# A change to a kernel

A Trainium2 kernel in raw Bass. Each change is traced through the code before it is run; then its result is given, and at the end why.

## The inputs

From the reference program:

~~~python
kernel_name = 'mk_gps_d2_gnn_r8_13fd0c'
~~~

The reference program's inputs, by name, type and shape:

~~~text
x: float32 [1250, 512]
src: int32 [21250]
dst: int32 [21250]
edge_attr_8: float32 [21250, 8]
L0_gnn_Wq: float32 [512, 512]
L0_gnn_bq: float32 [512]
L0_gnn_Wk: float32 [512, 512]
L0_gnn_bk: float32 [512]
L0_gnn_Wv: float32 [512, 512]
L0_gnn_bv: float32 [512]
L0_gnn_Wo: float32 [512, 512]
L0_gnn_bo: float32 [512]
L0_gnn_ln_att_g: float32 [512]
L0_gnn_ln_att_b: float32 [512]
L0_gnn_ln_ff_g: float32 [512]
L0_gnn_ln_ff_b: float32 [512]
L0_gnn_W1: float32 [1024, 512]
L0_gnn_b1: float32 [1024]
L0_gnn_W2: float32 [512, 1024]
L0_gnn_b2: float32 [512]
L0_mix_Wq: float32 [512, 512]
L0_mix_Wk: float32 [512, 512]
L0_mix_Wv: float32 [512, 512]
L0_mix_W1: float32 [512, 512]
L0_mix_W2: float32 [512, 512]
L0_ffn_W_f: float32 [1024, 512]
L0_ffn_b_f: float32 [512]
L0_ffn_W_i: float32 [1024, 512]
L0_ffn_b_i: float32 [512]
L0_ffn_W_c: float32 [1024, 512]
L0_ffn_b_c: float32 [512]
L0_ffn_W_o: float32 [1024, 512]
L0_ffn_b_o: float32 [512]
L1_gnn_W1: float32 [512, 256]
L1_gnn_b1: float32 [256]
L1_gnn_W2: float32 [256, 512]
L1_gnn_b2: float32 [512]
L1_mix_Wq: float32 [512, 512]
L1_mix_bq: float32 [512]
L1_mix_Wk: float32 [512, 512]
L1_mix_bk: float32 [512]
L1_mix_Wv: float32 [512, 512]
L1_mix_bv: float32 [512]
L1_mix_Wo: float32 [512, 512]
L1_mix_bo: float32 [512]
L1_ffn_Wr0: float32 [512, 4]
L1_ffn_W1_0: float32 [4, 512, 256]
L1_ffn_b1_0: float32 [4, 256]
L1_ffn_W2_0: float32 [4, 256, 512]
L1_ffn_b2_0: float32 [4, 512]
L1_ffn_Wr1: float32 [512, 8]
L1_ffn_W1_1: float32 [8, 512, 256]
L1_ffn_b1_1: float32 [8, 256]
L1_ffn_W2_1: float32 [8, 256, 512]
L1_ffn_b2_1: float32 [8, 512]
~~~

## The kernel

This version passes the check below. Parts that the changes do not touch are left out, as marked.

~~~python
from contextlib import ExitStack, contextmanager
import numpy as np
import concourse.bass as bass
from concourse import mybir
F32 = mybir.dt.float32
F16 = mybir.dt.float16
BF16 = mybir.dt.bfloat16
I32 = mybir.dt.int32
ALU = mybir.AluOpType
ACT = mybir.ActivationFunctionType
AX = mybir.AxisListType
RMAX = bass.bass_isa.ReduceOp.max
P = 128
N = 1250
E = 21250
C = 512
KC = C // P
RT = -(-N // P)
# ... lines 19 to 22 left out
HID = 1024
# ... lines 24 to 29 left out
GATES = 4
M16 = KC * GATES
Z_BITS = 20
SPREAD = 31
class Ctx:
    def __init__(self, nc):
        self.nc = nc
        self.chained = 0
        self.used = []
    @contextmanager
    def semaphore(self, name):
        handle = self.nc.alloc_semaphore(name=name)
        self.used.append(handle)
        yield handle
    def end_phase(self):
        self.nc.all_engine_barrier()
        self.nc.clear_and_free_semaphores(self.used)
        self.nc.all_engine_barrier()
        self.used = []
# ... lines 49 to 54 left out
def products(g, name, groups, evacuate, by="vector", loads=(), ring=4):
# ... lines 56 to 111 left out
def transposes(g, name, blocks, dst_of, dtype=F32, per_bank=4, by="vector"):
    nc = g.nc
    ident = g.ident if dtype == F32 else g.ident_bf
    m = blocks[0].shape[-1]
    batches = [blocks[i:i + per_bank] for i in range(0, len(blocks), per_bank)]
# ... lines 117 to 246 left out
def where(n):
    m, c = divmod(n, len(COLS))
    return m, slice(COLS[c][0], COLS[c][0] + COLS[c][1])
def tables(g, name, x, weights, biases, outs, relu=False, loads=()):
    nc = g.nc
    width = weights[0].shape[-1]
    jobs = [(i, r) for i in range(len(weights)) for r in range(RT)]
    with ExitStack() as ctx:
        bank = [ctx.enter_context(nc.psum_tensor(f"{name}_bank{i}", [P, 512], F32)) for i in range(4)]
# ... lines 256 to 262 left out
        def _(pe):
            for n, (i, r) in enumerate(jobs):
                if n >= 4:
                    pe.wait_ge(emptied, n - 3)
                for k in range(KC):
                    mm = pe.matmul(bank[n % 4][:, 0:width], x[:, k, r * P:(r + 1) * P], weights[i][:, k, :],
# ... lines 269 to 295 left out
        def sb(name, shape, dt=F32):
            return ctx.enter_context(nc.sbuf_tensor(name, shape, dt))
# ... lines 298 to 318 left out
        before = sb("before", [P, RT])
# ... lines 320 to 516 left out
        def sb(n, shape, dt=F32):
            return s0.enter_context(nc.sbuf_tensor(f"st_{n}", shape, dt))
        def sem(n):
            return s0.enter_context(g.semaphore(f"st_{n}"))
# ... lines 521 to 528 left out
        bank = [s0.enter_context(nc.psum_tensor(f"st_bank{i}", [P, 512], F32)) for i in range(2)] + mean[0:2]
# ... lines 530 to 723 left out
def scores_and_mix(g, table, s_table, sorted_e, lo, dst, tile_node, k_table, q_sb, score, x, xn, rows, feat, v, fold, qt):
# ... lines 725 to 735 left out
    with ExitStack() as s0:
        def sb(n, shape, dt=F32):
            return s0.enter_context(nc.sbuf_tensor(f"sm_{n}", shape, dt))
        def sem(n):
            return s0.enter_context(g.semaphore(f"sm_{n}"))
# ... lines 741 to 794 left out
        def _(pe):
# ... lines 796 to 823 left out
            def turn(i):
# ... lines 825 to 828 left out
            def spread_lo(u):
                if u * 4 % PT == 0:
                    turn(u * 4 // PT)
# ... lines 832 to 834 left out
                for t in range(4 * u, 4 * u + 4):
                    i, j = divmod(t, PT)
# ... lines 837 to 965 left out
def running_max(g, tag, score, start, peak, openness):
    nc = g.nc
    back = tag == "back"
    turn = (lambda ap: ap[:, ::-1]) if back else (lambda ap: ap)
    with ExitStack() as ctx:
        def sb(name, shape):
            return ctx.enter_context(nc.sbuf_tensor(f"{tag}_{name}", shape, F32))
# ... lines 973 to 990 left out
        shifted = turn(carry_t[:, :])
        on_vector(g, [
            lambda dve: dve.tensor_tensor_scan(state[:, :], turn(ends_t[:, 1, :]), turn(ends_t[:, 0, :]),
# ... lines 994 to 1010 left out
def segment_softmax_weights(g, sorted_e, score, table, s_table, p_table, room):
    nc = g.nc
    with ExitStack() as ctx:
        def sb(name, shape, dt=F32):
            return ctx.enter_context(nc.sbuf_tensor(name, shape, dt))
# ... lines 1016 to 1022 left out
        s_b, peak_f, peak_b = [
            room[:, :, :].rearrange("p k n -> p (k n)")[:, i * H * ST:(i + 1) * H * ST].rearrange("p (h t) -> p h t", h=H)
# ... lines 1025 to 1027 left out
        with g.semaphore("key_cleared") as cleared, g.semaphore("keys_in") as keys_in, nc.Block() as block:
# ... lines 1029 to 1072 left out
def attend(g, lo, dst, tile_node, v_table, p_table, weight, acc, loads):
# ... lines 1074 to 1078 left out
    W = C + H
    with ExitStack() as s0:
        def sb(n, shape, dt=F32):
            return s0.enter_context(nc.sbuf_tensor(f"at_{n}", shape, dt))
        def sem(n):
            return s0.enter_context(g.semaphore(f"at_{n}"))
# ... lines 1085 to 1088 left out
        passed, cleared, scaled, marked, squared = (sem("passed"), sem("cleared"), sem("scaled"), sem("marked"),
# ... lines 1090 to 1135 left out
        def _(dve):
            g.link(dve, dve.memset(acc[:, :], 0.0))
            dve.memset(one[:, :], 1.0)
            dve.tensor_scalar(minus_lo[:, :], lo[:, :], -1.0, None, ALU.mult).then_inc(cleared, 1)
            def scale(t):
# ... lines 1141 to 1145 left out
                dve.tensor_tensor(heads, heads, weight[:, t, 0:ON_DVE].unsqueeze(2).broadcast_to([P, ON_DVE, D]),
                                  ALU.mult).then_inc(scaled, 1)
            def add(t):
# ... lines 1149 to 1152 left out
                at = acc[:, bass.ds(node * W, W)]
                dve.tensor_tensor(at, at, banks[t % 4][:, 0:W], ALU.add).then_inc(added, 1)
# ... lines 1155 to 1162 left out
        def _(pe):
            for t in range(ST):
                i = t % R
                pe.wait_ge(scaled, t + 1)
# ... lines 1167 to 1172 left out
def kernel_body(nc, d, out):
    g = Ctx(nc)
    with ExitStack() as life:
        def sb(name, shape, dt=F32, scope=life):
            return scope.enter_context(nc.sbuf_tensor(name, shape, dt))
# ... lines 1178 to 1199 left out
        s_table = dram("s_table", (ST * P, H))
        p_table = dram("p_table", (ST * P, H))
        constants(g)
        scale = sb("l_scale", [P, 2])
        h_scale = sb("l_h_scale", [P, 2])
        edge = sb("edge", [P, ET, FIELDS])
        pos_i = sb("pos_i", [P, ET], I32)
        with ExitStack() as s0:
            tile_f = sb("tile_f", [1, ST], scope=s0)
            g.tile_numbers = sb("tile_numbers", [1, ST], scope=s0)
            tile_i = sb("tile_i", [1, ST], I32, scope=s0)
            with nc.Block() as block:
                @block.gpsimd
                def _(pool):
                    pool.iota(tile_i[:, :], pattern=[[1, ST]], base=0, channel_multiplier=0)
            on_vector(g, [lambda dve: dve.tensor_copy(g.tile_numbers[:, :], tile_i[:, :])])
            sort_edges(g, d["src"], d["dst"], d["attr"], d["src_by_tile"], table, tile_f, edge, pos_i)
            on_vector(g, [lambda dve: dve.tensor_copy(tile_node[:, :], tile_f[:, :])])
        x = sb("x", [P, KC, NP])
        xn = sb("xn", [P, KC, NP])
        g.end_phase()
        front = ExitStack()
        q_sb = sb("q_sb", [P, RT * C], scope=front)
        z, sq, feat = [sb(n, [P, KC, NP], scope=front) for n in ("z", "sq", "feat")]
        wh = sb("wh", [P, KC * GATES * C], scope=front)
        mix_rows = wh[:, 0:RT * C].rearrange("p (r c) -> p r c", r=RT)
        fold = wh[:, RT * C:RT * C + KC * C].rearrange("p (k n) -> p k n", k=KC)
        scatter_and_tables(g, d, edge, pos_i, table, x, xn, z, sq, feat, mix_rows, fold, wh, q_sb, [k_table, v_table],
                           scale, h_scale)
        g.end_phase()
        with ExitStack() as s0:
            sorted_e = sb("sorted_e", [P, ST, FIELDS], scope=s0)
            score = sb("score", [P, ST, H], scope=s0)
            scores_and_mix(g, table, s_table, sorted_e, lo_t, dst_t, tile_node, k_table, q_sb, score, x, xn,
                           mix_rows, feat, sq, fold, z)
            g.end_phase()
            segment_softmax_weights(g, sorted_e, score, table, s_table, p_table, feat)
        front.close()
        att = ExitStack()
        agg = sb("agg", [P, RT * (C + H)], scope=att)
        w1 = sb("w1", [P, KC, HID], scope=att)
        wo_w2 = sb("wo_w2", [P, HID // P * C], scope=att)
        columns = sb("columns", [P, 24 + M16], scope=att)
        late = sb("late", [P, KC * GATES * C], scope=att)
        flat = lambda w: w[:, :, :].rearrange("p k n -> p (k n)")
        with ExitStack() as s0:
            weight = sb("weight_t", [P, ST, H], scope=s0)
            attend(g, lo_t, dst_t, tile_node, v_table, p_table, weight, agg,
                   [(late[:, :], d["l_Wh"]), (wo_w2[:, 0:KC * C], d["g_Wo"]), (flat(w1), d["g_W1"]),
                    (columns[:, 0:4], d["g_bo"]), (columns[:, 4:12], d["g_b1"]), (columns[:, 12:16], d["g_b2"]),
                    (columns[:, 16:20], d["ln_ff_g"]), (columns[:, 20:24], d["ln_ff_b"]),
                    (columns[:, 24:24 + M16], d["l_b"])])
        g.end_phase()
        rows_and_lstm(g, d, x, xn, agg, wo_w2[:, :], w1, columns, late,
                      edge[:, :, :].rearrange("p t f -> p (t f)"), pos_i[:, :].bitcast(F32), scale, h_scale)
# ... lines 1255 to 1262 stand in the diff
def on_act(i):
    return (i < WO or i - LNF in (2, 3, 11, 12) or i - LNL in (2, 3)
            or (FF1 <= i < FF2 or i >= XIN) and i % 2 == 1)
def on_dve(i):
# ... lines 1267 to 1272 stand in the diff
def up_to(has, c, i):
    return c * sum(has(j) for j in range(STEPS)) + sum(has(j) for j in range(i + 1))
def rows_and_lstm(g, d, x, h, acc, wo_w2, w1, columns, late, spare_rows, spare_column, scale, h_scale):
    nc = g.nc
    with ExitStack() as s0:
        def sb(name, shape, dt=F32):
            return s0.enter_context(nc.sbuf_tensor(name, shape, dt))
        def sem(name):
            return s0.enter_context(g.semaphore(f"l_{name}"))
        xp = sb("l_xp", [P, 2, M16, W])
        w16 = sb("l_w16", [P, 2, KC, 4, 512], F16)
        in_scale = sb("l_in_scale", [P, 2, M16])
        hp = sb("l_hp", [P, 2, KC, 2 * SPREAD], F16)
        z = sb("l_z", [P, 2, 8])
        th = sb("l_th", [P, KC, GATES + 1])
        terms = sb("l_terms", [P, KC, 2])
        go = sb("l_go", [P, KC])
        tc = sb("l_tc", [P, KC])
        full = sb("l_full", [P, 2, KC])
        half_h = sb("l_half_h", [P, 2])
        b1_half = sb("l_b1_half", [P, HID // P])
        wh = late[:, :].rearrange("p (k m n) -> p k m n", k=KC, m=M16)
# ... lines 1295 to 1304 stand in the diff
        def scratch(c):
            room = xp[:, c % 2, :, :].rearrange("p m n -> p (m n)").rearrange("p (k n) -> p k n", n=W)
            return room[:, 0:8], room[:, 8:12], room[:, 12:16]
        banks = [[s0.enter_context(nc.psum_tensor(f"l_bank{i}{q}", [P, 512], F32)) for q in range(2)]
                 for i in range(2)]
        spare = s0.enter_context(nc.psum_tensor("l_spare", [P, 512], F32))
        row_bank = [s0.enter_context(nc.psum_tensor(f"l_row_bank{i}", [P, 512], F32)) for i in range(2)]
        stat = s0.enter_context(nc.psum_tensor("l_stat", [P, 512], F32))
        def pair(name):
            return [sem(f"{name}{q}") for q in range(2)]
        s_gates, s_turned, s_sum, s_tanh, s_terms, s_open, s_cell, s_tcell, s_full, s_h = [
            pair(n) for n in ("gates", "turned", "sum", "tanh", "terms", "open", "cell", "tcell", "full", "h")]
# ... lines 1317 to 1323 stand in the diff
            eng.wait_ge(row_pe, up_to(on_pe, c, i))
        def wait_act(eng, c, i):
            eng.wait_ge(row_act, up_to(on_act, c, i))
        def wait_dve(eng, c, i):
            eng.wait_ge(row_dve, up_to(on_dve, c, i))
        def packing(k, gate_n):
            v = wh[:, k, :, :].rearrange("p a n -> p (a n)").rearrange(
                "p (a q r) -> p a q r", q=GATES, r=32)[:, :, gate_n, :]
            o = w16[:, :, k, :, :].rearrange("p a j (b q r) -> p a (j b) q r", q=GATES, r=32)[:, :, :, gate_n, :]
            return v, o, scale[:, 0:1] if gate_n < 3 else scale[:, 1:2]
        @block.sync
# ... lines 1335 to 1344 stand in the diff
                            wait_pe(sp, *used[p])
                            at = (u * KC + 2 * p) * P
                            sp.dma_start(piece[:, p, :, :].rearrange("p k n -> p (k n)"),
# ... lines 1348 to 1355 stand in the diff
            def evicted(c, stage):
                return up_to(on_act, c, stage - 1) if stage in (FF1, XIN) else up_to(on_dve, c, stage)
            def unit(c, stage, u, p, src):
                if p == 0:
                    if stage == WO:
                        wait_act(pe, c, WO - 1)
                    elif stage == FF1:
                        wait_act(pe, c, LNF + 12)
                    elif stage == FF2:
                        wait_act(pe, c, FF1 + 15)
                    else:
# ... lines 1367 to 1374 stand in the diff
                    elif u >= 2:
                        pe.wait_ge(by, u - 1 + evicted(c, stage))
                bank = row_bank[0 if c > 0 else u % 2]
# ... lines 1378 to 1384 stand in the diff
                if c > 0 and i > 0:
                    wait_act(pe, c, i - 1)
# ... lines 1387 to 1394 stand in the diff
                for k in two:
                    mm = pe.matmul(bank, g.mean[:, :], src[:, k, :], start=k == 0, stop=k == KC - 1)
                mm.then_inc(row_pe, 1)
            def norm_step(c, i):
                hid, feat, sq = scratch(c)
                j = i - LNF if i < FF1 else i - LNL
                src = x2 if i < FF1 else x[:, :, c * W:(c + 1) * W]
                if j < 2:
                    wait_dve(pe, c, WO + 4 * j + 3 if i < FF1 else FF2 + 11 + 4 * j)
                    average(stat[:, 0:W], src, (2 * j, 2 * j + 1))
                else:
                    wait_act(pe, c, i - 1)
                    if j == 3:
                        wait_dve(pe, c, i - 1)
                    average(stat[:, W:2 * W], sq, (2 * j - 6, 2 * j - 5))
            def source(c, stage, second=False):
                hid, feat, sq = scratch(c)
                if stage == XIN:
# ... lines 1413 to 1419 stand in the diff
                    for u in range(units):
                        if stage == FF2 and u % KC == 0:
                            wait_dve(pe, 0, FF2 if u else FF1 + 8)
                        for p in range(2):
                            unit(0, stage, u, p, source(0, stage, u >= KC))
                    if units == 0:
                        for i in range(stage, stage + 5):
                            if on_pe(i):
                                norm_step(0, i)
            def rows(par, q, k, first=False, signal=None):
                for half in range(2):
                    for v in range(2):
                        for j in range(4):
                            mm = pe.matmul(banks[par][q][32 * j:32 * j + 32, 0:128],
                                           hp[:, par, k, 30 - 30 * v:62 - 30 * v],
                                           w16[:, half, k, j, 256 * q + 128 * v:256 * q + 128 * v + 128],
                                           start=first and half == 0 and v == 0,
                                           stop=k == KC - 1 and half == 1 and v == 1)
                if signal is not None:
                    mm.then_inc(signal, 1)
            def unread(k):
                for j in range(4):
                    pe.matmul(spare[32 * j:32 * j + 2, 0:512], w16[:, 0, k, j, 0:2], w16[:, 0, k, j, :],
                              start=True, stop=True)
            def step(t, par, busy=False, bare=False):
                pe.wait_ge(s_h[0], t + 1)
                rows(par, 0, 0, first=True)
                rows(par, 0, 1)
                rows(par, 1, 0, first=True)
                pe.wait_ge(s_h[1], t + 1)
                rows(par, 0, 2)
                rows(par, 0, 3, signal=s_gates[0])
                rows(par, 1, 1)
                rows(par, 1, 2)
                rows(par, 1, 3, signal=s_gates[1])
                for k in range(0 if bare else 1 if busy else 3):
                    unread(k)
            def steps_with_units(c, stage, start, end):
                a = (c - 1) * W + stage
                src = source(c, stage, start >= KC)
                with pe.Fori(start, end, 1) as u:
                    for p in range(2):
                        step(u * 2 + (a + p), p, busy=True)
                        unit(c, stage, u, p, src)
            def steps_with_norm(c, stage):
                a = (c - 1) * W
                end = FF1 if stage == LNF else XIN
                plain = stage + 5 + (stage + 5) % 2
                for i in range(stage, plain):
                    step(a + i, i % 2, bare=on_pe(i))
                    if on_pe(i):
                        norm_step(c, i)
                with pe.Fori(a + plain, a + end, 2) as t:
                    step(t, 0)
                    step(t + 1, 1)
            first_rows()
            pe.wait_ge(s_packed, M16)
            for c in range(1, CHUNKS):
# ... lines 1478 to 1484 stand in the diff
                    turn_block(c, i)
                steps_with_units(c, WO, 0, KC)
                steps_with_norm(c, LNF)
                steps_with_units(c, FF1, 0, 2 * KC)
                wait_dve(pe, c, FF1 + 8)
                steps_with_units(c, FF2, 0, KC)
                wait_dve(pe, c, FF2)
                steps_with_units(c, FF2, KC, 2 * KC)
                steps_with_norm(c, LNL)
                steps_with_units(c, XIN, 0, M16)
                with pe.Fori(a + STEPS, a + W - 2, 2) as t:
                    step(t, 0)
                    step(t + 1, 1)
            for t in range(a + W - 2, a + W):
                step(t, t % 2)
            with pe.Fori(a + W, N, 2) as t:
                step(t, 0)
                step(t + 1, 1)
        @block.scalar
        def _(act):
            def rows_step(c, i):
                hid, feat, sq = scratch(c)
                cs = slice(c * W, (c + 1) * W)
                if i < WO:
                    wait_pe(act, c, i)
                    act.activation(feat[:, i, :], row_bank[0 if c > 0 else i % 2][:, 0:W],
                                   ACT.Copy).then_inc(row_act, 1)
                elif i < FF1 or LNL <= i < XIN:
                    j = i - LNF if i < FF1 else i - LNL
                    to = feat if i < FF1 else h[:, :, cs]
                    if j in (2, 3):
                        wait_dve(act, c, i - 1)
                        act.activation(sq[:, 2 * j - 4:2 * j - 2, :], to[:, 2 * j - 4:2 * j - 2, :],
                                       ACT.Square).then_inc(row_act, 1)
                    else:
                        wait_dve(act, c, i - 1)
                        for k in (2 * j - 22, 2 * j - 21):
                            ins = act.activation(feat[:, k, :], feat[:, k, :], ACT.Identity, scale=gain[:, k:k + 1],
                                                 bias=shift[:, k:k + 1])
                        ins.then_inc(row_act, 1)
                elif i < FF2:
                    m = (i - FF1) // 2
                    wait_pe(act, c, i)
                    if m == 0:
                        act.wait_ge(s_scaled, 1)
                    if m >= 2:
                        wait_dve(act, c, FF1 + 2 * (m - 2) + 2)
                    bank = row_bank[0 if c > 0 else m % 2]
                    act.activation(gate[:, m % 2, :], bank[:, 0:W], ACT.Tanh, scale=0.5, bias=b1_half[:, m:m + 1])
                    act.activation(hid[:, m, :], bank[:, 0:W], ACT.Identity, scale=0.5,
                                   bias=b1_half[:, m:m + 1]).then_inc(row_act, 1)
                else:
                    m = (i - XIN) // 2
                    wait_pe(act, c, i)
                    act.activation(xp[:, c % 2, m, :], row_bank[0 if c > 0 else m % 2][:, 0:W], ACT.Identity,
                                   scale=in_scale[:, 0, m:m + 1], bias=in_scale[:, 1, m:m + 1]).then_inc(row_act, 1)
            def lay_input(row, par):
                act.activation(turn[:, par, :, :, 0:34:33].rearrange("p q g v -> p q v g"),
                               row.rearrange("p (g q v) a -> p (a q) v g", g=GATES, q=2),
                               ACT.Copy).then_inc(s_input, 1)
            def input_of(t):
                c, r = divmod(t, W)
                return xp[:, c % 2, :, r:r + 1]
            def step(t, par, row, c=0, i=None):
                for q in range(2):
                    act.wait_ge(s_sum[q], t + 1)
                    act.activation(th[:, 2 * q:2 * q + 2, 1:],
                                   z[:, q, :].rearrange("p (j m) -> p j m", m=GATES), ACT.Tanh,
                                   scale=2.0 ** -Z_BITS).then_inc(s_tanh[q], 1)
                for q in range(2):
                    act.wait_ge(s_cell[q], t + 1)
                    act.activation(tc[:, 2 * q:2 * q + 2], th[:, 2 * q:2 * q + 2, 0], ACT.Tanh,
                                   scale=0.5).then_inc(s_tcell[q], 1)
                lay_input(row, 1 - par)
                act.wait_ge(s_full[1], t + 1)
                column = slice(t, t + 1) if isinstance(t, int) else bass.ds(t, 1)
                act.activation(h[:, :, column].rearrange("p j a -> p (j a)"), full[:, par, :],
                               ACT.Copy).then_inc(s_kept, 1)
                if i is not None and on_act(i):
                    rows_step(c, i)
            act.preload_act_table(ACT.Tanh)
# ... lines 1566 to 1573 stand in the diff
            lay_input(input_of(0), 0)
            for c in range(1, CHUNKS):
                a = (c - 1) * W
                for t in range(a - 2 if a else 0, a):
                    if t == a - 1:
                        wait_act(act, c - 1, STEPS - 1)
                    step(t, t % 2, input_of(t + 1))
                for i in range(STEPS):
                    step(a + i, i % 2, input_of(a + i + 1), c, i)
                with act.Fori(a + STEPS, a + W - 2, 2) as t:
                    step(t, 0, xp[:, (c - 1) % 2, :, bass.ds(t + (1 - a), 1)])
                    step(t + 1, 1, xp[:, (c - 1) % 2, :, bass.ds(t + (2 - a), 1)])
            wait_act(act, CHUNKS - 1, STEPS - 1)
            for t in range(a + W - 2, a + W):
                step(t, t % 2, input_of(t + 1))
            a = a + W
            with act.Fori(a, N, 2) as t:
                step(t, 0, xp[:, (CHUNKS - 1) % 2, :, bass.ds(t + (1 - a), 1)])
                step(t + 1, 1, xp[:, (CHUNKS - 1) % 2, :, bass.ds(t + (2 - a), 1)])
        @block.vector
        def _(dve):
            def rows_step(c, i):
                hid, feat, sq = scratch(c)
                cs = slice(c * W, (c + 1) * W)
                if i < LNF:
                    m = (i - WO) // 2
                    wait_pe(dve, c, i)
                    dve.scalar_tensor_tensor(x2[:, m, :], row_bank[0 if c > 0 else m % 2][:, 0:W], bo[:, m:m + 1], h[:, m, cs],
                                             ALU.add, ALU.add).then_inc(row_dve, 1)
                elif i < FF1 or LNL <= i < XIN:
                    j = i - LNF if i < FF1 else i - LNL
                    src, to = (x2, feat) if i < FF1 else (x[:, :, cs], h[:, :, cs])
                    if j in (1, 2):
                        two = slice(2 * j - 2, 2 * j)
                        if j == 1:
                            wait_pe(dve, c, i)
                            wait_dve(dve, c, i - 1)
                        dve.tensor_tensor(to[:, two, :], src[:, two, :],
                                          stat[:, 0:W].unsqueeze(1).broadcast_to([P, 2, W]),
                                          ALU.subtract).then_inc(row_dve, 1)
                    elif j == 4:
                        wait_pe(dve, c, i)
                        g.link(dve, dve.tensor_scalar(rstd, stat[:, W:2 * W], EPS, None, ALU.add))
                        dve.tensor_scalar(gate[:, 1, :].bitcast(I32), rstd.bitcast(I32), 1, None,
                                          ALU.logical_shift_right).then_inc(row_dve, 1)
                    elif j < 10:
                        root, part = gate[:, 0, :], gate[:, 1, :]
                        wait_dve(dve, c, i - 1)
                        if j == 5:
                            g.link(dve, dve.tensor_scalar(root.bitcast(I32), part.bitcast(I32), -1.0, float(0x5f3759df),
                                                          ALU.mult, ALU.add))
                        for n in ((0,), (1, 2), (0, 1), (2, 0), (1, 2))[j - 5]:
                            if n == 0:
                                ins = dve.tensor_tensor(part, root, rstd, ALU.mult)
                            elif n == 1:
                                ins = dve.scalar_tensor_tensor(part, part, -0.5, root, ALU.mult, ALU.mult)
# ... lines 1630 to 1640 left out
                elif i <= FF2 and i % 2 == 0:
                    m = (i - FF1) // 2 - 1
# ... lines 1643 to 1645 left out
                elif i < FF2:
                    k = (i - FF1 - 3) // 2
                    dve.tensor_tensor(x[:, k, cs], x[:, k, cs], x2[:, k, :], ALU.add).then_inc(row_dve, 1)
                else:
                    u = (i - FF2) // 2
# ... lines 1651 to 1653 left out
                    if u < KC:
                        if u == 0:
                            wait_dve(dve, c, FF2)
# ... lines 1657 to 1661 left out
            def divide(r):
                dve.tensor_tensor(blocks[:, r, 0:C].rearrange("p (h e) -> p h e", h=H),
                                  blocks[:, r, 0:C].rearrange("p (h e) -> p h e", h=H),
                                  denom[:, 0, r, :].unsqueeze(2).broadcast_to([P, H, D]),
                                  ALU.mult).then_inc(s_divided, 1)
            def to_columns(t, par, q):
                dve.wait_ge(s_gates[q], t + 1)
                if q == 0:
                    dve.wait_ge(s_input, t + 1)
                dve.transpose(turn[:, par, q, :, 1:33],
                              banks[par][q][:, 0:128].rearrange("p (m r) -> p m r", r=32)).then_inc(s_turned[q], 1)
            def add_up(t, par, q):
                dve.wait_ge(s_turned[q], t + 1)
                three = turn[:, par, q, :, :].rearrange("p g (v e) -> p v g e", e=SPREAD)[:, :, :, 0:3]
                dve.tensor_reduce(z[:, q, :].rearrange("p (v g) -> p v g", g=GATES), three, AX.X,
                                  ALU.add).then_inc(s_sum[q], 1)
            def cell_terms(t, q):
                two = slice(2 * q, 2 * q + 2)
                dve.wait_ge(s_tanh[q], t + 1)
                dve.scalar_tensor_tensor(terms[:, two, :], th[:, two, 1:3], 1.0, th[:, two, 0:GATES + 1:GATES],
                                         ALU.add, ALU.mult).then_inc(s_terms[q], 1)
            def open_gate(t, q):
                two = slice(2 * q, 2 * q + 2)
                dve.scalar_tensor_tensor(go[:, two], th[:, two, 3], 1.0, half_h[:, :], ALU.add,
                                         ALU.mult).then_inc(s_open[q], 1)
            def cell_sum(t, q):
                two = slice(2 * q, 2 * q + 2)
                dve.wait_ge(s_terms[q], t + 1)
                dve.scalar_tensor_tensor(th[:, two, 0], terms[:, two, 0], 0.5, terms[:, two, 1], ALU.mult,
                                         ALU.add).then_inc(s_cell[q], 1)
            def high(t, par, q):
                two = slice(2 * q, 2 * q + 2)
                dve.wait_ge(s_tcell[q], t + 1)
                dve.wait_ge(s_open[q], t + 1)
                dve.tensor_tensor(hp[:, 1 - par, two, 30], go[:, two], tc[:, two], ALU.mult)
                dve.tensor_tensor(full[:, par, two], go[:, two], tc[:, two], ALU.mult).then_inc(s_full[q], 1)
            def low(t, par, q):
                two = slice(2 * q, 2 * q + 2)
                dve.wait_ge(s_full[q], t + 1)
                dve.tensor_tensor(hp[:, 1 - par, two, 31], full[:, par, two], hp[:, 1 - par, two, 30],
                                  ALU.subtract).then_inc(s_h[q], 1)
            def step(t, par, c=0, i=None):
                to_columns(t, par, 0)
                add_up(t, par, 0)
                to_columns(t, par, 1)
                cell_terms(t, 0)
                open_gate(t, 0)
                add_up(t, par, 1)
                cell_sum(t, 0)
                cell_terms(t, 1)
                high(t, par, 0)
                cell_sum(t, 1)
                low(t, par, 0)
                open_gate(t, 1)
                high(t, par, 1)
                low(t, par, 1)
                if i is not None and on_dve(i):
                    rows_step(c, i)
# ... lines 1720 to 1727 stand in the diff
            dve.tensor_scalar(b1_half[:, :], b1, 0.5, None, ALU.mult).then_inc(s_scaled, 1)
# ... lines 1729 to 1740 stand in the diff
            for u in range(2):
                g.link(dve, dve.tensor_copy(half_h[:, u:u + 1], h_scale[:, 0:1]))
            g.link(dve, dve.memset(th[:, :, :], 0.0))
            dve.memset(turn[:, :, :, :, :], 0.0).then_inc(s_clean, 1)
            g.link(dve, dve.memset(hp[:, 1, :, :], 0.0))
            dve.memset(hp[:, 0, 0:2, :], 0.0).then_inc(s_h[0], 1)
            dve.memset(hp[:, 0, 2:4, :], 0.0).then_inc(s_h[1], 1)
            for c in range(1, CHUNKS):
                a = (c - 1) * W
                for t in range(a - 2 if a else 0, a):
                    step(t, t % 2)
                for i in range(STEPS):
                    step(a + i, i % 2, c, i)
                with dve.Fori(a + STEPS, a + W - 2, 2) as t:
                    step(t, 0)
                    step(t + 1, 1)
            for t in range(a + W - 2, a + W):
                step(t, t % 2)
            with dve.Fori(a + W, N, 2) as t:
                step(t, 0)
                step(t + 1, 1)
            dve.wait_ge(s_h[1], N + 1)
            dve.wait_ge(s_kept, N)
            dve.scalar_tensor_tensor(x[:, :, 0:N], h[:, :, 0:N], h_scale[:, 1:2], x[:, :, 0:N], ALU.mult, ALU.add)
SLOTS = 8
def layer_1(g, d, x, xn, lo_t, dst_t, tile_node, r_table, chosen_0, chosen_1, out):
    nc = g.nc
    flat = lambda w: w[:, :, :].rearrange("p k n -> p (k n)")
    W = 257
    with ExitStack() as s0:
        def sb(name, shape, dt=F32, scope=s0):
            return scope.enter_context(nc.sbuf_tensor(name, shape, dt))
        w1 = sb("c_w1", [P, KC, 256])
        b1 = sb("c_b1", [P, 256])
        w2 = sb("c_w2", [P, 2, C])
        b2 = sb("c_b2", [1, C])
        r = sb("c_r", [P, RT, 256])
        acc = sb("c_acc", [P, RT * W])[:, :]
        wq, wk, wv = [sb(f"a_w{n}", [P, KC, C]) for n in "qkv"]
        bk, bv = sb("a_bk", [P, C]), sb("a_bv", [P, C])
        bq, bo = sb("a_bq", [P, KC]), sb("a_bo", [P, KC])
        q, k, v = sb("a_q", [P, KC, NP]), sb("a_k", [P, RT, C]), sb("a_v", [P, RT, C])
        kv, ks = sb("a_kv", [P, KC, P]), sb("a_ks", [P, KC, P])
        layer_norm(g, "ln1", x, xn, sq=feature_major(v[:, :, :].rearrange("p r c -> p (r c)")),
                   loads=[(flat(w1), d["c_W1"]), (b1[:, :], d["c_b1"].partition_broadcast(P)),
                          (flat(w2), d["c_W2"]), (b2[:, :], d["c_b2"])]
                   + [(flat(w), d[f"a_W{n}"]) for w, n in ((wq, "q"), (wk, "k"), (wv, "v"))]
                   + [(bk[:, :], d["a_bk"].partition_broadcast(P)), (bv[:, :], d["a_bv"].partition_broadcast(P)),
                      (bq[:, :], d["a_bq"]), (bo[:, :], d["a_bo"])])
        with ExitStack() as s1:
            graph_and_attention(g, d, s1, x, xn, lo_t, dst_t, tile_node, r_table, w1, b1, r, acc, wq, wk, wv, bk, bv,
                                bq, bo, q, k, v, kv, ks)
        rt = k[:, :, :].rearrange("p r c -> p (r c)")[:, 0:2 * NP].rearrange("p (k n) -> p k n", k=2)
        edges_t = v[0:1, :, :].rearrange("p r c -> p (r c)")[:, 0:NP]
        a3 = acc.rearrange("p (r w) -> p r w", w=W)
        on_vector(g, [lambda dve: dve.tensor_tensor(r[:, :, :], r[:, :, :], a3[:, :, 0:256], ALU.add),
# ... lines 1797 to 1816 left out
def graph_and_attention(g, d, s0, x, xn, lo_t, dst_t, tile_node, r_table, w1, b1, r, acc, wq, wk, wv, bk, bv, bq, bo,
                        q, k, v, kv, ks):
    nc = g.nc
    W = 257
# ... lines 1821 to 1826 left out
    def sb(n, shape, dt=F32):
        return s0.enter_context(nc.sbuf_tensor(f"ga_{n}", shape, dt))
    def sem(n):
        return s0.enter_context(g.semaphore(f"ga_{n}"))
# ... lines 1831 to 1879 left out
    def _(pe):
# ... lines 1881 to 1887 left out
        def attention(n):
# ... lines 1889 to 1909 left out
            elif n < F0:
                i, over = divmod(n - O0, 2)
# ... lines 1912 to 1924 left out
        for i in range(RT):
            if i >= 4:
                pe.wait_ge(r_added, i - 3)
            for c in range(KC):
                mm = pe.matmul(tile_bank[i % 4][:, 0:256], xn[:, c, i * P:(i + 1) * P], w1[:, c, :], start=(c == 0),
# ... lines 1930 to 1964 left out
    def _(dve):
# ... lines 1966 to 1970 left out
        def add(t):
# ... lines 1972 to 1975 left out
            at = acc[:, bass.ds(node * W, W)]
            dve.tensor_tensor(at, at, tile_bank[t % 4][:, 0:W], ALU.add).then_inc(added, 1)
# ... lines 1978 to 1986 left out
        def attention(n):
# ... lines 1988 to 1999 left out
            elif O0 <= n < F0:
                i, over = divmod(n - O0, 2)
# ... lines 2002 to 2020 left out
        g.link(dve, dve.memset(acc[:, :], 0.0))
# ... lines 2022 to 2048 left out
def expert_tiles(g, scope, level, n_e):
    def sb(name, shape):
        return scope.enter_context(g.nc.sbuf_tensor(f"e{level}_{name}", shape, F32))
    F = 256 // P
    return (sb("wr", [P, KC, n_e]), sb("w1", [P, n_e, KC, 256]), sb("w2", [P, n_e, F, C]), sb("b1", [P, n_e * F]),
            sb("b2", [n_e, C]))
def expert_loads(d, level, tiles):
    wr, w1, w2, b1, b2 = tiles
    return [(wr[:, :, :].rearrange("p k n -> p (k n)"), d[f"e_Wr{level}"]),
            (w1[:, :, :, :].rearrange("p e k n -> p (e k n)"), d[f"e_W1_{level}"]),
            (w2[:, :, :, :].rearrange("p e k n -> p (e k n)"), d[f"e_W2_{level}"]),
            (b1[:, :], d[f"e_b1_{level}"]), (b2[:, :], d[f"e_b2_{level}"])]
def experts(g, level, n_e, src, tiles, chosen_d, dst, next_loads=(), x=None, out=None):
    nc = g.nc
    F = 256 // P
    wr, w1, w2, b1, b2 = tiles
    with ExitStack() as s0:
        def sb(name, shape, dt=F32):
            return s0.enter_context(nc.sbuf_tensor(f"e{level}_{name}", shape, dt))
# ... lines 2068 to 2135 left out
        sem = {n: s0.enter_context(g.semaphore(f"e{level}_{n}")) for n in
               ("turned", "shares_in", "sent", "hidden", "relu", "weighed", "summed", "stored",
                "next", "out")}
# ... lines 2139 to 2165 left out
        def _(pe):
            def first_layer(n):
# ... lines 2168 to 2170 left out
                for f in range(F):
                    for k in range(KC):
                        mm = pe.matmul(h_bank[n % 2][f][:, 0:w], w1[:, e, k, f * P:(f + 1) * P], src[:, k, a:a + w],
# ... lines 2174 to 2234 left out
def kernel(**inputs):
# ... lines 2236 to 2269 left out
    L["l_Wx"] = by_unit(np.concatenate([a[f"L0_ffn_W_{n}"][:C] for n in order], 1))
    L["l_Wh"] = weight(np.stack([a[f"L0_ffn_W_{n}"][C:].reshape(C, KC, 4, 32) for n in order], 3)
                       .transpose(0, 2, 1, 3, 4).reshape(C, -1))
    L["l_b"] = np.stack([a[f"L0_ffn_b_{n}"].reshape(KC, P) for n in order], 0).reshape(M16, P).T
# ... lines 2274 to 2295 left out
~~~

## The check

Each version is built for the chip and then run in the instruction-level simulator with its race detector on. The run must end, and the outputs must be finite and agree with the reference within bounds. A version can fail by a data race, a semaphore race, a deadlock, NaN or inf, wrong values, a read of memory that it has not written, or a refusal by the build. The simulator fills memory that was never written with NaN and refuses most reads of bytes that still belong to an earlier tile.

## Change 1, to the kernel above

~~~diff
--- before.py
+++ after.py
@@ -1255,8 +1255,9 @@
         att.close()
         g.end_phase()
         layer_1(g, d, x, xn, lo_t, dst_t, tile_node, r_table, chosen_0, chosen_1, out)
-W = 256
-CHUNKS = RT * P // W
+W = 128
+PER = W // P
+CHUNKS = RT // PER
 TURN, WO, LNF, FF1, FF2, LNL, XIN, STEPS = 0, 4, 12, 26, 42, 58, 70, 102
 def on_pe(i):
     return i < LNF or FF1 <= i < LNL or i >= XIN or i - LNF in (0, 1, 3, 4) or i - LNL in (0, 1, 3, 4)
@@ -1267,6 +1268,8 @@
     return (WO <= i < LNF and i % 2 == 1 or i - LNF in (1, 2, *range(4, 12)) or i - LNL in (1, 2, *range(4, 12))
             or FF1 + 2 <= i <= FF2 and (i % 2 == 0 or i - FF1 in (3, 5, 7, 9)) or FF2 <= i < LNL and i % 2 == 1)
 UNITS = ((WO, KC), (FF1, 2 * KC), (FF2, 2 * KC), (XIN, M16))
+PACK_AT = (*range(FF2, FF2 + 12, 2), *range(XIN, XIN + 30, 3))
+HALF_WX = KC * HID
 SOURCE = {WO: "g_Wo", FF1: "g_W1", FF2: "g_W2", XIN: "l_Wx"}
 def loads_of(c, stage):
     return (c - 1) * sum(n for _, n in UNITS) + sum(n for s, n in UNITS if s < stage)
@@ -1295,10 +1298,17 @@
         bo, b1, b2 = columns[:, 0:4], columns[:, 4:12], columns[:, 12:16]
         gain, shift, bias = columns[:, 16:20], columns[:, 20:24], columns[:, 24:24 + M16]
         blocks = acc[:, :].rearrange("p (r w) -> p r w", r=RT)
-        turn = acc[:, 0:16 * 2 * SPREAD].rearrange("p (a q g e) -> p a q g e", a=2, q=2, g=GATES)
+        turn = sb("l_turn", [P, 16 * 2 * SPREAD]).rearrange("p (a q g e) -> p a q g e", a=2, q=2, g=GATES)
         denom = spare_column[:, 0:2 * RT * H].rearrange("p (a r h) -> p a r h", a=2, r=RT)
-        weights = {WO: wo_w2, FF1: w1[:, :, :].rearrange("p k n -> p (k n)"), FF2: wo_w2, XIN: late[:, :]}
-        piece = weights[FF1][:, 0:4 * P].rearrange("p (a k n) -> p a k n", a=2, k=2)
+        w1_flat = w1[:, :, :].rearrange("p k n -> p (k n)")
+        def weights(stage, u, k):
+            at = (u * KC + k) * P
+            if stage == XIN:
+                room, at = (w1_flat, at) if at < HALF_WX else (wo_w2, at - HALF_WX)
+            else:
+                room = w1_flat if stage == FF1 else wo_w2
+            return room[:, at:at + P]
+        piece = w1_flat[:, 0:4 * P].rearrange("p (a k n) -> p a k n", a=2, k=2)
         x2 = spare_rows[:, 0:KC * W].rearrange("p (k n) -> p k n", k=KC)
         rstd = spare_rows[:, KC * W:(KC + 1) * W]
         gate = spare_rows[:, (KC + 1) * W:(KC + 3) * W].rearrange("p (b n) -> p b n", b=2)
@@ -1317,7 +1327,7 @@
         s_kept, s_input, s_clean = sem("kept"), sem("input"), sem("clean")
         row_pe, row_act, row_dve = sem("row_pe"), sem("row_act"), sem("row_dve")
         s_divided, s_high, s_packed, s_scaled, wx_in, w2_in = (sem("divided"), sem("high"), sem("packed"),
-                                                        sem("scaled"), sem("wx_in"), sem("w2_in"))
+                                                        sem("scaled"), pair("wx_in"), sem("w2_in"))
         piece_in = pair("piece_in")
         block = s0.enter_context(nc.Block(no_gpsimd_drain=True))
         def wait_pe(eng, c, i):
@@ -1335,10 +1345,12 @@
         def _(sp):
             wait_pe(sp, 0, LNF - 1)
             sp.dma_start(wo_w2, d["g_W2"]).then_inc(w2_in, 16)
-            sp.wait_ge(s_packed, M16)
-            sp.dma_start(late[:, :], d["l_Wx"]).then_inc(wx_in, 16)
+            wait_pe(sp, 0, FF2 - 1)
+            sp.dma_start(w1_flat, d["l_Wx"][:, 0:HALF_WX]).then_inc(wx_in[0], 16)
+            wait_pe(sp, 0, LNL - 1)
+            sp.dma_start(wo_w2, d["l_Wx"][:, HALF_WX:]).then_inc(wx_in[1], 16)
             for c in range(1, CHUNKS):
-                used = [(c - 1, STEPS - 2 + p if c > 1 else FF2 - 1) for p in range(2)]
+                used = [(c - 1, STEPS - 2 + p if c > 1 else XIN + M16 - 1) for p in range(2)]
                 for stage, units in UNITS:
                     for u in range(units):
                         for p in range(2):
@@ -1348,8 +1360,8 @@
                                          d[SOURCE[stage]][:, at:at + 2 * P]).then_inc(piece_in[p], 16)
                             used[p] = (c, stage + 2 * u + p)
             sp.wait_ge(w2_in, 16)
-            sp.wait_ge(wx_in, 16)
             for p in range(2):
+                sp.wait_ge(wx_in[p], 16)
                 sp.wait_ge(piece_in[p], 16 * loads_of(CHUNKS, WO))
         @block.tensor
         def _(pe):
@@ -1367,8 +1379,8 @@
                         wait_dve(pe, c, LNL + 11)
                     if c == 0 and stage == FF2:
                         pe.wait_ge(w2_in, 16)
-                    if c == 0 and stage == XIN:
-                        pe.wait_ge(wx_in, 16)
+                    if c == 0 and stage == XIN and u % (M16 // 2) == 0:
+                        pe.wait_ge(wx_in[u // (M16 // 2)], 16)
                     by = row_act if stage in (FF1, XIN) else row_dve
                     if c > 0:
                         pe.wait_ge(by, u + evicted(c, stage))
@@ -1378,7 +1390,7 @@
                 if c > 0:
                     pe.wait_ge(piece_in[p], u * 16 + 16 * (loads_of(c, stage) + 1))
                 for k in (2 * p, 2 * p + 1):
-                    w = piece[:, p, k % 2, :] if c > 0 else weights[stage][:, (u * KC + k) * P:(u * KC + k + 1) * P]
+                    w = piece[:, p, k % 2, :] if c > 0 else weights(stage, u, k)
                     mm = pe.matmul(bank[:, 0:W], w, src[:, k, :], start=k == 0, stop=k == KC - 1)
                 mm.then_inc(row_pe, 1)
             def turn_block(c, i):
@@ -1387,8 +1399,8 @@
                 elif i >= 2:
                     wait_act(pe, c, i - 2)
                 bank = row_bank[0 if c > 0 else i % 2]
-                for r in range(2):
-                    mm = pe.transpose(bank[:, r * P:(r + 1) * P], blocks[:, 2 * c + r, i * P:(i + 1) * P],
+                for r in range(PER):
+                    mm = pe.transpose(bank[:, r * P:(r + 1) * P], blocks[:, PER * c + r, i * P:(i + 1) * P],
                                       g.ident[:, :])
                 mm.then_inc(row_pe, 1)
             def average(bank, src, two):
@@ -1413,7 +1425,7 @@
                     return h[:, :, c * W:(c + 1) * W]
                 return feat if stage in (WO, FF1) else hid[:, KC:, :] if second else hid[:, 0:KC, :]
             def first_rows():
-                pe.wait_ge(s_divided, 2)
+                pe.wait_ge(s_divided, PER)
                 for i in range(WO):
                     turn_block(0, i)
                 for stage, units in ((WO, KC), (LNF, 0), (FF1, 2 * KC), (FF2, 2 * KC), (LNL, 0), (XIN, M16)):
@@ -1478,7 +1490,7 @@
                 a = (c - 1) * W
                 for t in range(a - 2 if a else 0, a):
                     step(t, t % 2)
-                pe.wait_ge(s_divided, 2 * c + 2)
+                pe.wait_ge(s_divided, PER * (c + 1))
                 wait_act(pe, c - 1, STEPS - 1)
                 for i in range(WO):
                     step(a + i, i % 2, bare=True)
@@ -1566,8 +1578,8 @@
             for i in range(STEPS):
                 if on_act(i):
                     rows_step(0, i)
-                if WO <= i < WO + M16:
-                    v, o, s = packing(*divmod(i - WO, GATES))
+                if i in PACK_AT:
+                    v, o, s = packing(*divmod(PACK_AT.index(i), GATES))
                     act.activation(o[:, 0], v, ACT.Copy, scale=s).then_inc(s_high, 1)
             wait_act(act, 0, STEPS - 1)
             act.wait_ge(s_clean, 1)
@@ -1720,8 +1732,8 @@
             g.link(dve, dve.tensor_scalar(denom[:, 1, :, :], blocks[:, :, C:], 0.0, None, ALU.is_equal))
             g.link(dve, dve.tensor_tensor(denom[:, 0, :, :], blocks[:, :, C:], denom[:, 1, :, :], ALU.add))
             g.link(dve, dve.reciprocal(denom[:, 0, :, :], denom[:, 0, :, :]))
-            divide(0)
-            divide(1)
+            for r in range(PER):
+                divide(r)
             g.link(dve, dve.memset(in_scale[:, 0, :], 2.0 ** (Z_BITS - 1)))
             g.link(dve, dve.memset(in_scale[:, 0, 3 * KC:], 2.0 ** Z_BITS))
             dve.tensor_tensor(in_scale[:, 1, :], bias, in_scale[:, 0, :], ALU.mult)
@@ -1729,12 +1741,12 @@
             for i in range(STEPS):
                 if on_dve(i):
                     rows_step(0, i)
-                if WO <= i < WO + M16:
-                    v, o, s = packing(*divmod(i - WO, GATES))
-                    dve.wait_ge(s_high, i - WO + 1)
+                if i in PACK_AT:
+                    v, o, s = packing(*divmod(PACK_AT.index(i), GATES))
+                    dve.wait_ge(s_high, PACK_AT.index(i) + 1)
                     dve.scalar_tensor_tensor(o[:, 1], v, s, o[:, 0], ALU.mult, ALU.subtract).then_inc(s_packed, 1)
-                if FF2 + 4 <= i < FF2 + 4 + RT - 2:
-                    divide(i - FF2 - 2)
+                if XIN + 1 <= i < XIN + 1 + 3 * (RT - PER) and (i - XIN - 1) % 3 == 0:
+                    divide(PER + (i - XIN - 1) // 3)
             for par in range(2):
                 for q in range(2):
                     dve.memset(banks[par][q][:, :], 0.0)
~~~

### Trace

1. Hunks in order.
- `W` 256→128, with `PER = 1` and `CHUNKS = 10`. This resizes `l_xp`, the scratch, `x2`, `rstd`, `gate`, the `stat` halves and every `a = (c - 1) * W`.
- `PACK_AT` and `HALF_WX` are new.
- `turn` leaves `acc` for its own tile `l_turn`. `weights` becomes a function that puts `l_Wx` in `w1` and `wo_w2`.
- `wx_in` becomes a pair.
- Sync: two half loads of `l_Wx`, a new `used` start value, and final waits on both semaphores.
- PE: waits on `wx_in[u // 8]`, fetches weights by call, and uses PER in `turn_block` and in the `s_divided` waits.
- ACT and DVE: packing moves to `PACK_AT`. `divide` runs once up front and nine times from XIN + 1.

2. Chunk arithmetic. KC = 4, M16 = 16, RT = 10. CHUNKS = 10, and 10 * 128 = 1280 columns, the same span as 5 * 256. Does the row work fit in a chunk? STEPS = 102, and the following loop runs from a + 102 to a + 126, which is 12 trips of two. Steps a + 126 and a + 127 come from the next chunk's prologue, or from the tail. For c = 9, a = 1024: the tail gives 1150 and 1151, then `Fori(a + W, N, 2)` runs 1152..1249. All starts are even, so parity 0 then 1 holds, and PE, ACT and DVE share these ranges. Every t from 0 to 1249 occurs once.

3. Input reads on ACT. In the unrolled part `input_of(a+i+1)` reaches a + 102, which is column 102 of chunk c-1. The Fori reads up to `t + (2 - a)` with t = a + 124, column 126. Step a + 126 reads column 127, and step a + 127 reads column 0 of the next chunk, after `wait_act(act, c - 1, STEPS - 1)`. In the last loop a = 1152, t = 1248 reads column 98, below 128, in chunk 9's half (parity 1). In bounds.

4. Scratch against inputs. `scratch(c)` regroups 16 * 128 elements as 16 rows of 128: 8 hid, 4 feat, 4 sq. Can chunk c's scratch overwrite an input still to be read? Half c % 2 last serves column 127 of chunk c-2, read by ACT in step a - 2. ACT's own first feat write comes two steps later, after its step a - 1 waited for `s_sum`, which DVE raises only behind its wait for the `s_input` of that lay_input. DVE's hid writes come after its step waits `s_input` at t + 1, and that count includes the older lay_input. Closed.

5. `stat`: columns 0:128 and 128:256 of one bank. Two groups share the bank. The `has_written` clear covers the whole bank on the written quadrants, by the Trainium skill's PSUM page, so interleaved groups would break. Order on PE is j = 0, 1 (group one, complete) and then j = 3, 4 (group two). The first group is never continued after the second starts, so its data stay.

6. `turn`. The old place, `acc[:, 0:992]`, covered blocks 0 and most of 1. With PER = 1 block 1 is needed after the memset, so separation matters, and it is done. 16 * 62 = 992 splits into 2*2*4*62. The writer before first use is `dve.memset(turn...)` with `s_clean`, which ACT awaits before `lay_input(input_of(0), 0)`; DVE's own first use waits for `s_input` behind that. Space: `l_turn` adds 3968 bytes while `l_xp` shrinks from 32768 to 16384, so the sum falls. One form is new: `.rearrange` directly on what `sb` returns, where the other printed lines slice first. Whether the tensor handle carries that method is not settled by a printed line. It remains a small doubt.

7. `weights`. XIN: at = (u*4+k)*128. u = 0 gives 0; u = 7, k = 3 gives 3968, ending at 4096 in `w1_flat` (KC * HID = 4096). u = 8 gives 4096 → 0 in `wo_w2`; u = 15, k = 3 ends at 4096 of its 8 * 512 = 4096. FF1 and FF2 have 8 units, ending at 4096; WO has 4, ending at 2048. The unit order of `l_Wx` is the one the piece loads also use.

8. Half loads. Does the first overwrite FF1 weights in use? `wait_pe(sp, 0, FF2 - 1)` counts all sixteen FF1 increments (i = 26..41), each on the matmul itself, and the Trainium skill's TensorE page says matmuls complete in program order. The second load waits for LNL - 1 = 57, the last FF2 matmul. PE had waited `w2_in` before FF2, so the g_W2 load precedes the new load of `wo_w2`. PE waits `wx_in[0]` at u = 0 and `wx_in[1]` at u = 8. Each semaphore has one DMA of 16, so no mixed increments can meet a wait.

9. `piece` lies in `w1_flat[:, 0:512]`. Chunk 1's first loads wait for XIN + 15, which is u = 7, p = 1, the last reader of `w1`. PE's `wx_in[0]` wait before that orders the two DMA writes. Later `used` values are (c, stage + 2u + p) as before. Per chunk 36 loads per p; the final count is 9 * 36 * 16 = 5184 per semaphore, matching `loads_of(CHUNKS, WO)` = 324.

10. Packing. `range(42, 54, 2)` gives six and `range(70, 100, 3)` gives 70..97, ten: 16 in all, all below 102. `late` is no longer overwritten, so late packing is safe. The DVE wait is index + 1 against ACT's one increment each; in each engine the entry follows the row step of the same i. Is there a cycle at i = 42? ACT needs DVE only up to i = 38 for FF1's last unit, then packs; DVE at 42 needs ACT's earlier rows and that pack. At 70 ACT needs only LNL results from DVE, both behind it. At 71, ACT waits for PE, which waits for DVE at LNL + 11 = 69. No cycle. `s_packed` reaches 16, awaited before the first recurrent step.

11. Divide. i = 71, 74, ..., 95 gives r = 1..9; with `divide(0)` there are 10 increments. PE waits c + 1, reaching 10 at c = 9, and DVE issues all of them before the steps start. Block c's transpose therefore follows its divide; block 0's transpose is disjoint from later divides. The reciprocal of `denom` is linked before the first divide, and `denom` lies in `spare_column`, away from `x2` and `gate`.

12. Reuse of `h`. ACT writes column a of `h` only after its step a - 1 waited for chunk c-1's last XIN eviction, so PE has read those columns. The smaller slices end at 1280. Row work for chunk c touches columns beyond the current recurrent ones.

13. Weighing. Capacity, counts, buffer lifetimes and waits all close. The riskiest new access is the chunk 1 piece load over the first half of `l_Wx`; it closes at `XIN + M16 - 1`. What remains is the handle form of `rearrange` in step 6, a possible build refusal. The forecast is a pass.

Verdict before the run: it passes the check (chance of passing: 82 in 100).

### Result

The version passed the check. It also gave the right result on a Trainium2 chip.

## Why change 1 passed

A near version failed with a semaphore race:

~~~text
SemaphoreRace: PE (I-17401) waits for semaphore $131 l_wx_in >= 16, which can be met by SP (I-15937) (incremented it to 16) and also by SP (I-15939) (incremented it to 32): on hardware the wait may pass after either.
~~~

From that version to this one:

~~~diff
--- before.py
+++ after.py
@@ -1328,5 +1328,5 @@
         row_pe, row_act, row_dve = sem("row_pe"), sem("row_act"), sem("row_dve")
         s_divided, s_high, s_packed, s_scaled, wx_in, w2_in = (sem("divided"), sem("high"), sem("packed"),
-                                                        sem("scaled"), sem("wx_in"), sem("w2_in"))
+                                                        sem("scaled"), pair("wx_in"), sem("w2_in"))
         piece_in = pair("piece_in")
         block = s0.enter_context(nc.Block(no_gpsimd_drain=True))
@@ -1347,7 +1347,7 @@
             sp.dma_start(wo_w2, d["g_W2"]).then_inc(w2_in, 16)
             wait_pe(sp, 0, FF2 - 1)
-            sp.dma_start(w1_flat, d["l_Wx"][:, 0:HALF_WX]).then_inc(wx_in, 16)
+            sp.dma_start(w1_flat, d["l_Wx"][:, 0:HALF_WX]).then_inc(wx_in[0], 16)
             wait_pe(sp, 0, LNL - 1)
-            sp.dma_start(wo_w2, d["l_Wx"][:, HALF_WX:]).then_inc(wx_in, 16)
+            sp.dma_start(wo_w2, d["l_Wx"][:, HALF_WX:]).then_inc(wx_in[1], 16)
             for c in range(1, CHUNKS):
                 used = [(c - 1, STEPS - 2 + p if c > 1 else XIN + M16 - 1) for p in range(2)]
@@ -1361,6 +1361,6 @@
                             used[p] = (c, stage + 2 * u + p)
             sp.wait_ge(w2_in, 16)
-            sp.wait_ge(wx_in, 32)
             for p in range(2):
+                sp.wait_ge(wx_in[p], 16)
                 sp.wait_ge(piece_in[p], 16 * loads_of(CHUNKS, WO))
         @block.tensor
@@ -1381,5 +1381,5 @@
                         pe.wait_ge(w2_in, 16)
                     if c == 0 and stage == XIN and u % (M16 // 2) == 0:
-                        pe.wait_ge(wx_in, 16 + 16 * (u // (M16 // 2)))
+                        pe.wait_ge(wx_in[u // (M16 // 2)], 16)
                     by = row_act if stage in (FF1, XIN) else row_dve
                     if c > 0:
~~~

The easiest place to break was the split load of `l_Wx`. One DMA refills `w1_flat` after `wait_pe(sp, 0, FF2 - 1)`, and the other refills `wo_w2` after `wait_pe(sp, 0, LNL - 1)`. Nothing makes SP wait for the first to land before it issues the second, so both can be in flight.

The line that keeps it right is `pe.wait_ge(wx_in[u // (M16 // 2)], 16)` with `pair("wx_in")`. Each semaphore receives exactly one increment of 16, so u = 0 can be released only by the first half and u = 8 only by the second.

The near version put both increments on one `wx_in`. Its message names PE (I-17401) waiting for >= 16, met by SP (I-15937) or SP (I-15939). That is the u = 0 wait, where `16 + 16 * (u // (M16 // 2))` gives 16. The rule comes from the message. The Trainium skill's DMA page gives the hardware reason: engines finish independently, so early increments of a later DMA can fill the count of an earlier one. PE could then read unlanded columns of `w1_flat` (harm on a chip not run).

The remaining reuse is ordered too: `XIN + M16 - 1` is 85, the last matmul that reads `w1_flat` before the `piece` loads overwrite its first 512 columns.

The trace in hindsight. The forecast was right. Step 8 decided it: "Each semaphore has one DMA of 16" is exactly what the near version lacked, and step 9 closes the `piece` overwrite at 85. Recounted: 12 trips per chunk; 4 + 8 + 8 + 16 = 36 loads per chunk per p, 9 * 36 = 324, times 16 = 5184 per semaphore; 6 + 10 = 16 packings; 1 + 9 = 10 divides; weights end at 4096 in both rooms. The one open doubt, in step 6, whether what `sb` returns takes `.rearrange` directly, is settled by the successful build. Step 4's remark on DVE's hid writes rests partly on left-out lines of `rows_step`.

To carry over. When one DMA load is split into two that can be in flight together, check that each consumer's wait counts both halves or sits on a semaphore that only its own half increments. Check also that each half is issued only after the last matmul that reads the buffer it overwrites.
